# Causal self-attention split into two 64-query halves: masks, query tile layout, score/softmax shapes, probability transpose, and a duplicated value tile for the AV product

A Trainium2 kernel in Tile, reviewed for correctness before it was run.

## The reference

~~~python
import numpy as np
import jax
import jax.numpy as jnp
def _softmax(x, axis=-1):
    return jax.nn.softmax(x, axis=axis)
def _gelu(x):
    return jax.nn.gelu(x, approximate=True)
def _silu(x):
    return jax.nn.silu(x)
def _sigmoid(x):
    return jax.nn.sigmoid(x)
def _layernorm(x, axis=-1, eps=1e-05):
    m = jnp.mean(x, axis=axis, keepdims=True)
    v = jnp.var(x, axis=axis, keepdims=True)
    return (x - m) / jnp.sqrt(v + eps)
def _scatter_add(tgt, idx, src, axis=0):
    return tgt.at[idx].add(src)
def _segment_sum(src, seg, n):
    return jax.ops.segment_sum(src, seg, n)
kernel_name = 'mk_decoder_preln_d1_seqx_r8_2d640b'
def setup_inputs(seed: int=0):
    np.random.seed(seed)
    _w = jnp.asarray
    def _rec_inputs():
        import jax
        import jax.numpy as jnp
        _rk = jax.random.key(seed)
        x = 0.0001212 + 1 * jax.random.normal(jax.random.fold_in(_rk, 1), (8, 128, 512), jnp.float32)
        _lenS = 128 - jax.random.randint(jax.random.fold_in(_rk, 7), (8,), 0, max(1, 128 // 4) + 1, jnp.int32)
        _lenS2 = 128 - jax.random.randint(jax.random.fold_in(_rk, 8), (8,), 0, max(1, 128 // 4) + 1, jnp.int32)
        _ctx_4096P = jax.random.normal(jax.random.fold_in(_rk, 11), (8, 16, 512), jnp.float32)
        _ctx_4096c = jax.random.dirichlet(jax.random.fold_in(_rk, 511), 0.3 * jnp.ones((16,), jnp.float32), (8, 128))
        _ctx_4096t = jnp.einsum('bsk,bkd->bsd', _ctx_4096c, _ctx_4096P)
        _ctx_4096t = _ctx_4096t * jax.lax.rsqrt(jnp.mean(jnp.square(_ctx_4096t)) + 1e-12) * 0.953939
        ctx_4096 = -0.000125008 + 0.999885 * (_ctx_4096t + 0.3 * jax.random.normal(jax.random.fold_in(_rk, 611), (8, 128, 512), jnp.float32))
        return (x, ctx_4096)
    x, ctx_4096 = _rec_inputs()
    def _L0_attn_setup():
        import jax, jax.numpy as jnp
        import numpy as np
        NUM_HEADS = 32
        NUM_KV_HEADS = 8
        HEAD_DIM = 128
        key = jax.random.key(seed)
        ks = jax.random.split(key, 5)
        B, S, H = (2, 256, 512)
        Dq = NUM_HEADS * HEAD_DIM
        Dkv = NUM_KV_HEADS * HEAD_DIM
        return {'hidden_states': jax.random.normal(ks[0], (B, S, H), jnp.float32), 'w_q': jax.random.normal(ks[1], (H, Dq), jnp.float32) * 0.02, 'w_k': jax.random.normal(ks[2], (H, Dkv), jnp.float32) * 0.02, 'w_v': jax.random.normal(ks[3], (H, Dkv), jnp.float32) * 0.02, 'w_o': jax.random.normal(ks[4], (Dq, H), jnp.float32) * 0.02}
    _L0_attn_all = _L0_attn_setup()
    _L0_attn_in = {k: v for k, v in _L0_attn_all.items() if k in ('w_q', 'w_k', 'w_v', 'w_o')}
    del _L0_attn_all
    def _L0_xattn_setup():
        import jax, jax.numpy as jnp
        import numpy as np
        N, C, S = (16, 64, 512)
        rng = jax.random.key(seed)
        k1, k2, k3 = jax.random.split(rng, 3)
        return {'key': jax.random.normal(k1, (N, C, S), dtype=jnp.float32), 'value': jax.random.normal(k2, (N, C, S), dtype=jnp.float32), 'query': jax.random.normal(k3, (N, C, S), dtype=jnp.float32)}
    _L0_xattn_all = _L0_xattn_setup()
    _L0_xattn_in = {k: v for k, v in _L0_xattn_all.items() if k in ()}
    del _L0_xattn_all
    def _L0_ffn_setup():
        import jax, jax.numpy as jnp
        import numpy as np
        HIDDEN = 512
        INTER = 1376
        GROUPSIZE = 128
        PACK = 8
        def dequant_gptq(qweight, scales, zeros, groupsize):
            K = qweight.shape[0] * PACK
            N = qweight.shape[1]
            k = jnp.arange(K)
            q = qweight[k // PACK, :] >> (k % PACK * 4)[:, None] & 15
            n = jnp.arange(N)
            z = zeros[:, n // PACK] >> (n % PACK * 4)[None, :] & 15
            s = scales.astype(jnp.float32)
            zp = (z.astype(jnp.float32) + 1.0) * s
            g = k // groupsize
            return q.astype(jnp.float32) * s[g] - zp[g]
        key = jax.random.key(seed)
        ks = jax.random.split(key, 11)
        imax = 2147483647
        G_h = HIDDEN // GROUPSIZE
        G_i = (INTER + GROUPSIZE - 1) // GROUPSIZE
        x = (jax.random.normal(ks[0], (2, 256, HIDDEN), dtype=jnp.float32) * 0.5).astype(jnp.float16)
        return {'x': x, 'gate_qweight': jax.random.randint(ks[1], (HIDDEN // PACK, INTER), 0, imax, dtype=jnp.int32), 'gate_scales': (jax.random.uniform(ks[2], (G_h, INTER), dtype=jnp.float32) * 0.01 + 0.001).astype(jnp.float16), 'gate_zeros': jax.random.randint(ks[3], (G_h, INTER // PACK), 0, imax, dtype=jnp.int32), 'up_qweight': jax.random.randint(ks[4], (HIDDEN // PACK, INTER), 0, imax, dtype=jnp.int32), 'up_scales': (jax.random.uniform(ks[5], (G_h, INTER), dtype=jnp.float32) * 0.01 + 0.001).astype(jnp.float16), 'up_zeros': jax.random.randint(ks[6], (G_h, INTER // PACK), 0, imax, dtype=jnp.int32), 'down_qweight': jax.random.randint(ks[7], (INTER // PACK, HIDDEN), 0, imax, dtype=jnp.int32), 'down_scales': (jax.random.uniform(ks[8], (G_i, HIDDEN), dtype=jnp.float32) * 0.01 + 0.001).astype(jnp.float16), 'down_zeros': jax.random.randint(ks[9], (G_i, HIDDEN // PACK), 0, imax, dtype=jnp.int32)}
    _L0_ffn_all = _L0_ffn_setup()
    _L0_ffn_in = {k: v for k, v in _L0_ffn_all.items() if k in ('gate_qweight', 'gate_scales', 'gate_zeros', 'up_qweight', 'up_scales', 'up_zeros', 'down_qweight', 'down_scales', 'down_zeros')}
    del _L0_ffn_all
    return {'x': x, 'ctx_4096': ctx_4096, 'L0_attn_w_q': _L0_attn_in['w_q'], 'L0_attn_w_k': _L0_attn_in['w_k'], 'L0_attn_w_v': _L0_attn_in['w_v'], 'L0_attn_w_o': _L0_attn_in['w_o'], 'L0_ffn_gate_qweight': _L0_ffn_in['gate_qweight'], 'L0_ffn_gate_scales': _L0_ffn_in['gate_scales'], 'L0_ffn_gate_zeros': _L0_ffn_in['gate_zeros'], 'L0_ffn_up_qweight': _L0_ffn_in['up_qweight'], 'L0_ffn_up_scales': _L0_ffn_in['up_scales'], 'L0_ffn_up_zeros': _L0_ffn_in['up_zeros'], 'L0_ffn_down_qweight': _L0_ffn_in['down_qweight'], 'L0_ffn_down_scales': _L0_ffn_in['down_scales'], 'L0_ffn_down_zeros': _L0_ffn_in['down_zeros']}
def reference(x, ctx_4096, L0_attn_w_q, L0_attn_w_k, L0_attn_w_v, L0_attn_w_o, L0_ffn_gate_qweight, L0_ffn_gate_scales, L0_ffn_gate_zeros, L0_ffn_up_qweight, L0_ffn_up_scales, L0_ffn_up_zeros, L0_ffn_down_qweight, L0_ffn_down_scales, L0_ffn_down_zeros):
    import jax
    import jax.numpy as jnp
    def _L0_attn_ref(hidden_states, w_q, w_k, w_v, w_o):
        import jax, jax.numpy as jnp
        import numpy as np
        NUM_HEADS = 32
        NUM_KV_HEADS = 8
        HEAD_DIM = 128
        B, S, _ = hidden_states.shape
        Hq, Hkv, D = (NUM_HEADS, NUM_KV_HEADS, HEAD_DIM)
        g = Hq // Hkv
        scale = D ** (-0.5)
        q = (hidden_states @ w_q).reshape(B, S, Hkv, g, D)
        k = (hidden_states @ w_k).reshape(B, S, Hkv, D)
        v = (hidden_states @ w_v).reshape(B, S, Hkv, D)
        scores = jnp.einsum('bqhgd,bkhd->bhgqk', q, k) * scale
        causal = jnp.tril(jnp.ones((S, S), dtype=bool))
        scores = jnp.where(causal, scores, -jnp.inf)
        probs = jax.nn.softmax(scores.astype(jnp.float32), axis=-1).astype(q.dtype)
        attn = jnp.einsum('bhgqk,bkhd->bqhgd', probs, v)
        attn = attn.reshape(B, S, Hq * D)
        return attn @ w_o
    def _L0_xattn_ref(key, value, query):
        import jax, jax.numpy as jnp
        import numpy as np
        N, C, S = (16, 64, 512)
        KC = key.shape[1]
        sim = jnp.einsum('ncs,nds->ncd', key, query) * KC ** (-0.5)
        sim = jax.nn.softmax(sim, axis=1)
        context = jnp.einsum('ncd,nds->ncs', sim, value)
        return context
    def _L0_ffn_ref(x, gate_qweight, gate_scales, gate_zeros, up_qweight, up_scales, up_zeros, down_qweight, down_scales, down_zeros):
        import jax, jax.numpy as jnp
        import numpy as np
        HIDDEN = 512
        INTER = 1376
        GROUPSIZE = 128
        PACK = 8
        def dequant_gptq(qweight, scales, zeros, groupsize):
            K = qweight.shape[0] * PACK
            N = qweight.shape[1]
            k = jnp.arange(K)
            q = qweight[k // PACK, :] >> (k % PACK * 4)[:, None] & 15
            n = jnp.arange(N)
            z = zeros[:, n // PACK] >> (n % PACK * 4)[None, :] & 15
            s = scales.astype(jnp.float32)
            zp = (z.astype(jnp.float32) + 1.0) * s
            g = k // groupsize
            return q.astype(jnp.float32) * s[g] - zp[g]
        B, S, H = x.shape
        x2 = x.reshape(-1, H).astype(jnp.float32)
        Wg = dequant_gptq(gate_qweight, gate_scales, gate_zeros, GROUPSIZE)
        Wu = dequant_gptq(up_qweight, up_scales, up_zeros, GROUPSIZE)
        Wd = dequant_gptq(down_qweight, down_scales, down_zeros, GROUPSIZE)
        gate = x2 @ Wg
        up = x2 @ Wu
        inter = gate * jax.nn.sigmoid(gate) * up
        out = (inter @ Wd).astype(jnp.float16)
        return out.reshape(B, S, H)
    x = x + _L0_attn_ref(_layernorm(x, axis=-1), L0_attn_w_q, L0_attn_w_k, L0_attn_w_v, L0_attn_w_o)
    x = x + _L0_xattn_ref(ctx_4096, ctx_4096, _layernorm(x, axis=-1))
    x = x + _L0_ffn_ref(_layernorm(x, axis=-1), L0_ffn_gate_qweight, L0_ffn_gate_scales, L0_ffn_gate_zeros, L0_ffn_up_qweight, L0_ffn_up_scales, L0_ffn_up_zeros, L0_ffn_down_qweight, L0_ffn_down_scales, L0_ffn_down_zeros)
    return x
_drawn_inputs = setup_inputs
def setup_inputs(seed=0):
    import zlib
    import numpy as np
    out = dict(_drawn_inputs(seed))
    spreads = {}
    factors = {}
    for name, (base, spread) in spreads.items():
        noise = np.random.default_rng([zlib.crc32(name.encode()), seed]).standard_normal(out[name].shape)
        drawn = base * np.exp(spread * noise) if base else spread * noise
        out[name] = jnp.asarray(drawn.astype(out[name].dtype))
    for name, factor in factors.items():
        out[name] = (out[name] * factor).astype(out[name].dtype)
    return out
~~~

## The kernel before

This version passed the check below.

~~~python
from contextlib import ExitStack
import concourse.bass as bass
import concourse.tile as tile
from concourse import mybir
from concourse.masks import make_identity
from concourse._compat import with_exitstack
F32 = mybir.dt.float32
F32R = mybir.dt.float32r
F16 = mybir.dt.float16
BF16 = mybir.dt.bfloat16
I32 = mybir.dt.int32
I8 = mybir.dt.int8
AF = mybir.ActivationFunctionType
ALU = mybir.AluOpType
PSUM = bass.MemoryType.PSUM
P = 128
B = 8
H = 512
KT = 4
NG = 8
GH = 4
NH = 32
HB = 4
TH = 512
INTER = 1376
NFT = 11
EPS = 1e-5
SCALE = 128 ** -0.5
BIG = 3.0e38
NEG = -1.0e37
TINY = 1.0e-20
HSCALE = 2.0**11
ASCALE = 2.0
WNORM = 2.0**10
ONORM = 2.0**15
PSCALE = 2.0**6
ROOT = 2.0**-104
NF_POOL = {"g": (0, 1, 2, 3, 4, 9, 10), "u": (0, 1, 2, 3, 4)}
@with_exitstack
def tile_decoder(
    ctx: ExitStack,
    tc: tile.TileContext,
    x: bass.AP,
    cx: bass.AP,
    wq: bass.AP,
    wk: bass.AP,
    wv: bass.AP,
    wo: bass.AP,
    gq: bass.AP,
    gs: bass.AP,
    gz: bass.AP,
    uq: bass.AP,
    us: bass.AP,
    uz: bass.AP,
    dq: bass.AP,
    dsc: bass.AP,
    dz: bass.AP,
    out: bass.AP,
):
    nc = tc.nc
    def pool(name, bufs=1, **kw):
        return tc.alloc_tile_pool(name=name, bufs=bufs, **kw)
    const = pool("const")
    xres = pool("xres")
    small = pool("small", 4)
    nqp = pool("nq")
    dram = pool("dram", space=bass.MemoryType.DRAM)
    ident = const.tile([P, P], F32, name="ident")
    make_identity(nc, ident)
    mask = const.tile([P, P], F32, name="mask")
    nc.gpsimd.memset(mask, 0.0)
    nc.gpsimd.affine_select(
        mask, mask, [[-1, P]], ALU.is_ge, NEG, base=0, channel_multiplier=1
    )
    mhalf = const.tile([P, 1], F32, name="mhalf")
    nc.vector.memset(mhalf, -0.5)
    sh = const.tile([P, 1], I32, name="sh")
    nc.gpsimd.iota(sh, [[0, 1]], base=0, channel_multiplier=1)
    nc.vector.tensor_scalar(sh, sh, 7, 2, ALU.bitwise_and, ALU.logical_shift_left)
    xr = [xres.tile([P, H], F32, name=f"xr{b}", tag=f"xr{b}") for b in range(B)]
    def split(hi, lo, src, lo_eng=None):
        a = nc.scalar.copy(hi, src)
        if hi.dtype == F32R:
            hi = hi.bitcast(F32)
        b = (lo_eng or nc.vector).tensor_tensor(lo, src, hi, ALU.subtract)
        return a, b
    def issue_after(later, earlier):
        tc.add_manual_dep(
            later.ins,
            earlier.ins.name,
            mybir.DependencyInfo(mybir.DependencyClass.NoSync, mybir.DependencyReason.DATA),
            reason="pace",
        )
    def mm3(ps, parts, start=True, stop=True):
        n = len(parts)
        for i, (lh, ll, rh, rl) in enumerate(parts):
            nc.tensor.matmul(ps, lh, rh, start=start and i == 0, stop=False)
            nc.tensor.matmul(ps, lh, rl, start=False, stop=False)
            nc.tensor.matmul(ps, ll, rh, start=False, stop=stop and i == n - 1)
    def layernorm(dst, src, scale=1.0):
        st = small.tile([P, 6], F32, name="st", tag="st")
        mv = small.tile([P, 2], F32, name="mv", tag="mv")
        first = nc.vector.bn_stats(st, src)
        nc.vector.bn_aggr(mv, st)
        rs = small.tile([P, 1], F32, name="rs", tag="rs")
        nc.vector.tensor_scalar(
            rs, mv[:, 1:2], EPS, scale**-2, ALU.add, ALU.mult
        )
        rstd = small.tile([P, 1], F32, name="rstd", tag="rstd")
        power = nc.gpsimd.tensor_tensor(rstd, rs, mhalf, ALU.pow)
        last = nc.vector.tensor_scalar(
            dst, src, mv[:, 0:1], rstd, ALU.subtract, ALU.mult
        )
        return first, power, last
    psum = pool("psum", space=PSUM)
    BANKS = {"j": 2, "s": 2, "a": 2, "o": 2}
    def bank(tag, shape, name):
        return psum.tile(shape, F32, name=name, tag=tag, bufs=BANKS[tag])
    wop = pool("wo", 8)
    work = pool("work", 2)
    vp = pool("v", 8)
    kp = pool("k", 2)
    qp = pool("q", 8)
    rawp = pool("raw", 2)
    hp = pool("hT", side="right")
    wqp = pool("wq", 8, side="right")
    wkp = pool("wk", 2, side="right")
    wvp = pool("wv", 1, side="right")
    deqp = pool("deq", 1, side="right")
    hT = [
        [hp.tile([P, KT, TH], F16, name=f"hT{p}{h}", tag=f"hT{p}{h}") for h in range(2)]
        for p in "hl"
    ]
    ones = const.tile([P, P], BF16, name="ones")
    nc.vector.memset(ones, 2.0)
    wq_t, wk_t, wv_t, wo_t = {}, {}, {}, {}
    q_t, k_t, v_t = {}, {}, {}
    raw_t = {}
    sc_t = {}
    soft_t = {}
    pace = {}
    unsc_t = {}
    def fetch_wq(g, pieces=((0, GH),)):
        src = wq[:, g * TH : (g + 1) * TH].rearrange("(kt p) d -> p kt d", p=P)
        raw_t["q", g] = raw = rawp.tile([P, KT, TH], F32, name="rawq", tag="rawq")
        for a, b in pieces:
            nc.sync.dma_start(raw[:, :, a * P : b * P], src[:, :, a * P : b * P])
    def fetch_wk(g):
        raw_t["k", g] = raw = rawp.tile([P, KT, P], F32, name="rawk", tag="rawk")
        nc.sync.dma_start(
            raw, wk[:, g * P : (g + 1) * P].rearrange("(kt p) d -> p kt d", p=P)
        )
    def fetch_wv(pr):
        raw_t["v", pr] = raw = rawp.tile(
            [P, KT, 2 * P], F32, name="rawv", tag="rawv", bufs=1
        )
        nc.sync.dma_start(
            raw, wv[:, pr * 2 * P : (pr + 1) * 2 * P].rearrange("(kt p) d -> p kt d", p=P)
        )
    def fetch_wo(g):
        raw_t["o", g] = raw = rawp.tile([P, GH, H], F32, name="rawo", tag="rawo")
        nc.sync.dma_start(
            raw, wo[g * TH : (g + 1) * TH, :].rearrange("(j p) c -> p j c", p=P)
        )
    def sumsq(kind, g, i, j, n=1):
        raw = raw_t[kind, g]
        if kind == "q":
            view = raw[:, :, j * P : (j + 1) * P]
        elif kind in "kv":
            view = raw
        else:
            view = raw[:, i * GH // n : (i + 1) * GH // n, :]
        key = "ss", kind, g
        if key not in raw_t:
            cols = GH if kind == "q" else n
            raw_t[key] = small.tile([P, cols], F32, name="ss" + kind, tag="ss" + kind)
        col = j if kind == "q" else i
        junk = work.tile([P, 2 * TH], BF16, name="junk", tag="junk", bufs=1)
        free = view.shape[1] * view.shape[2]
        ins = nc.scalar.activation(
            junk[:, :free].rearrange("p (a t) -> p a t", a=view.shape[1]),
            view,
            AF.Square,
            accum_out=raw_t[key][:, col : col + 1],
        )
        if pace:
            issue_after(ins, pace["exp"])
        return ins
    def scales(kind, g, cols=None):
        ss = raw_t["ss", kind, g]
        n = ss.shape[1]
        c0, c1 = cols or (0, n)
        m = c1 - c0
        sb = small.tile([P, m], BF16, name="sb", tag=f"sb{m}")
        nc.vector.tensor_copy(sb, ss[:, c0:c1])
        ps = bank("a", [P, GH], "ps_n")
        w = m if kind == "q" else 1
        if w == m:
            nc.tensor.matmul(ps[:, :w], ones, sb, start=True, stop=True)
        else:
            for i in range(m):
                nc.tensor.matmul(
                    ps[:, :1], ones, sb[:, i : i + 1], start=i == 0, stop=i == m - 1
                )
        norm = ONORM if kind == "o" else WNORM
        r = small.tile([P, w], F32, name="r", tag=f"r{w}")
        nc.vector.tensor_scalar(
            r.bitcast(I32),
            ps[:, :w].bitcast(I32),
            0x7F000000,
            1,
            ALU.bitwise_and,
            ALU.logical_shift_right,
        )
        nc.vector.tensor_scalar(r, r, ROOT, 2.0**64 / norm, ALU.max, ALU.mult)
        if (kind, g) not in sc_t:
            sc_t[kind, g] = small.tile(
                [P, GH if kind == "q" else 1], F32, name="sc" + kind, tag="sc" + kind
            )
        sc = sc_t[kind, g]
        nc.vector.reciprocal(sc[:, c0:c1] if kind == "q" else sc, r)
    def soft_scale(g):
        t = small.tile([P, GH], F32, name="soft", tag="soft")
        nc.vector.tensor_scalar(
            t, sc_t["q", g], sc_t["k", g], -(ASCALE**2) / SCALE, ALU.mult, ALU.mult
        )
        nc.vector.reciprocal(t, t)
        soft_t[g] = t
    def out_scale(g):
        t = small.tile([P, 1], F32, name="unsc", tag="unsc")
        nc.vector.tensor_scalar(
            t, sc_t["v", g // 2], sc_t["o", g], ASCALE, ALU.mult, ALU.mult
        )
        nc.vector.reciprocal(t, t)
        unsc_t[g] = t
    def convert(hi, lo, raw, sc, direct=False):
        if direct:
            a = nc.scalar.activation(hi, raw, AF.Copy, scale=sc)
            b = nc.vector.scalar_tensor_tensor(lo, raw, sc, hi, ALU.mult, ALU.subtract)
            return a, b
        wide = sc
        while len(wide.shape) < len(raw.shape):
            wide = wide.unsqueeze(2)
        a = nc.gpsimd.tensor_tensor(
            raw, raw, wide.to_broadcast(list(raw.shape)), ALU.mult
        )
        if pace:
            issue_after(a, pace["mul"])
        b, c = split(hi, lo, raw, nc.gpsimd)
        return a, b, c
    def prep_wq(g, j, direct=False):
        hi = wqp.tile([P, KT, P], F16, name="wqh", tag="wqh")
        lo = wqp.tile([P, KT, P], F16, name="wql", tag="wql")
        wq_t[g * GH + j] = hi, lo
        raw = raw_t["q", g][:, :, j * P : (j + 1) * P]
        return convert(hi, lo, raw, sc_t["q", g][:, j : j + 1], direct)
    def prep_wk(g, direct=False):
        hi = wkp.tile([P, KT, P], F16, name="wkh", tag="wkh")
        lo = wkp.tile([P, KT, P], F16, name="wkl", tag="wkl")
        wk_t[g] = hi, lo
        return convert(hi, lo, raw_t["k", g], sc_t["k", g], direct)
    def prep_wv(pr, i):
        hi = wvp.tile([P, 2, 2 * P], F16, name="wvh", tag=f"wvh{i}")
        lo = wvp.tile([P, 2, 2 * P], F16, name="wvl", tag=f"wvl{i}")
        wv_t[pr, i] = hi, lo
        convert(hi, lo, raw_t["v", pr][:, 2 * i : 2 * i + 2, :], sc_t["v", pr])
    def prep_wo(g, j):
        hi = wop.tile([P, H], F16, name="woh", tag="woh")
        lo = wop.tile([P, H], F16, name="wol", tag="wol")
        wo_t[g * GH + j] = hi, lo
        convert(hi, lo, raw_t["o", g][:, j, :], sc_t["o", g])
    def transpose4(src, tag):
        ps = bank(tag, [P, KT, P], "ps_x")
        for k in range(KT):
            nc.tensor.transpose(ps[:, k, :], src[:, k * P : (k + 1) * P], ident)
        return ps
    def load_h(b, tag="s"):
        half, bb = divmod(b, HB)
        h1 = work.tile([P, H], F32, name="h1", tag=tag, bufs=3 if tag == "s" else 1)
        ln = layernorm(h1, xr[b], ASCALE)
        ps = transpose4(h1, "o")
        cs = slice(bb * P, (bb + 1) * P)
        return ln + split(hT[0][half][:, :, cs], hT[1][half][:, :, cs], ps)
    def proj(ps, w, half, cs):
        wh, wl = w
        mm3(
            ps,
            [
                (wh[:, k, :], wl[:, k, :], hT[0][half][:, k, cs], hT[1][half][:, k, cs])
                for k in range(KT)
            ],
        )
    def proj_q(g, half, j, pieces=(slice(0, TH),)):
        ps = bank("j", [P, TH], "ps_q")
        qh = qp.tile([P, TH], F16, name="qh", tag="qh")
        ql = qp.tile([P, TH], F16, name="ql", tag="ql")
        q_t[g, half, j] = qh, ql
        for cs in pieces:
            proj(ps[:, cs], wq_t[g * GH + j], half, cs)
            split(qh[:, cs], ql[:, cs], ps[:, cs])
            yield
    def proj_k(g, half, pieces=((0, HB),)):
        ps = bank("j", [P, HB, P], "ps_k")
        k2 = kp.tile([P, HB, 2, P], F16, name="k2", tag="k2")
        k_t[g, half] = k2
        for b0, b1 in pieces:
            cs = slice(b0 * P, b1 * P)
            proj(ps[:, b0:b1, :].rearrange("p b t -> p (b t)"), wk_t[g], half, cs)
            split(k2[:, b0:b1, 0, :], k2[:, b0:b1, 1, :], ps[:, b0:b1, :])
            yield
    def proj_v(pr, b):
        half, bb = divmod(b, HB)
        cs = slice(bb * P, (bb + 1) * P)
        ps = bank("j", [P, 2 * P], "ps_v")
        parts = []
        for k in range(KT):
            wh, wl = wv_t[pr, k // 2]
            parts.append(
                (
                    hT[0][half][:, k, cs],
                    hT[1][half][:, k, cs],
                    wh[:, k % 2, :],
                    wl[:, k % 2, :],
                )
            )
        mm3(ps, parts)
        vh = vp.tile([P, 2 * P], F16, name="vh", tag="vh")
        vl = vp.tile([P, 2 * P], F16, name="vl", tag="vl")
        nc.scalar.activation(vh, ps, AF.Copy, scale=1.0 / PSCALE)
        nc.vector.scalar_tensor_tensor(
            vl, ps, 1.0 / PSCALE, vh, ALU.mult, ALU.subtract
        )
        v_t[pr, b] = vh, vl
    def softmax_rows(s, nheads, reduce, mul_eng, scale=None):
        negm = small.tile([P, nheads], F32, name="negm", tag="negm")
        sums = small.tile([P, nheads], F32, name="sums", tag="sums")
        rec = small.tile([P, nheads], F32, name="rec", tag="rec")
        for j in range(nheads):
            reduce(j, negm[:, j : j + 1])
        for j in range(nheads):
            exp = nc.scalar.activation(
                s[:, j, :],
                s[:, j, :],
                AF.Exp,
                bias=negm[:, j : j + 1],
                scale=-1.0,
                accum_out=sums[:, j : j + 1],
            )
        nc.vector.reciprocal(rec, sums)
        if scale is not None:
            mul_eng.tensor_scalar(rec, rec, scale, None, ALU.mult)
        mul = mul_eng.tensor_tensor(
            s, s, rec.unsqueeze(2).to_broadcast([P, nheads, P]), ALU.mult
        )
        return exp, mul
    def run(gen):
        for _ in gen:
            pass
    st_p = {}
    st_a = {}
    paces = {}
    def att_s(g, b):
        half, bb = divmod(b, HB)
        k2 = k_t[g, half]
        kh, kl = k2[:, bb, 0, :], k2[:, bb, 1, :]
        cs = slice(bb * P, (bb + 1) * P)
        ps = bank("s", [P, GH, P], "ps_sc")
        for j in range(GH):
            qh, ql = q_t[g, half, j]
            mm3(ps[:, j, :], [(qh[:, cs], ql[:, cs], kh, kl)])
        s = work.tile([P, GH, P], F32, name="s", tag="s", bufs=3)
        def reduce(j, negm):
            nc.vector.tensor_tensor_reduce(
                s[:, j, :],
                ps[:, j, :],
                mask,
                soft_t[g][:, j : j + 1],
                BIG,
                ALU.add,
                ALU.min,
                negm,
            )
        paces[g, b] = softmax_rows(s, GH, reduce, nc.gpsimd, PSCALE)
        rows = s.rearrange("p a t -> p (a t)")
        pb = work.tile([P, 2, GH * P], F16, name="pb", tag="pb")
        split(pb[:, 0, :], pb[:, 1, :], rows, nc.gpsimd)
        pt = work.tile([P, 2, GH, P], F16, name="pt", tag="pt", bufs=3)
        nc.sync.dma_start_transpose(
            pt.rearrange("p a j t -> p (a j) t"), pb.rearrange("p a t -> p (a t)")
        )
        st_p[g, b] = pt
    def att_v(g, b):
        pt = st_p.pop((g, b))
        th, tl = (pt[:, k, :, :].rearrange("p j t -> p (j t)") for k in range(2))
        vh, vl = v_t[g // 2, b]
        cs = slice((g % 2) * P, (g % 2 + 1) * P)
        ps = bank("a", [P, GH * P], "ps_at")
        mm3(ps, [(vh[:, cs], vl[:, cs], th, tl)])
        ah = work.tile([P, GH * P], F16, name="ah", tag="ah")
        al = work.tile([P, GH * P], F16, name="al", tag="al")
        split(ah, al, ps)
        st_a[g, b] = ah, al
    def att_o(g, b):
        ah, al = st_a.pop((g, b))
        ps = bank("o", [P, H], "ps_o")
        parts = []
        for j in range(GH):
            wh, wl = wo_t[g * GH + j]
            js = slice(j * P, (j + 1) * P)
            parts.append((ah[:, js], al[:, js], wh, wl))
        mm3(ps, parts)
        return nc.vector.scalar_tensor_tensor(
            xr[b], ps, unsc_t[g], xr[b], ALU.mult, ALU.add
        )
    sF = {}
    n8 = {
        "g": nqp.tile([P, KT, INTER], I8, name="n8g"),
        "u": nqp.tile([P, KT, INTER], I8, name="n8u"),
        "d": nqp.tile([P, NFT, H], I8, name="n8d"),
    }
    quant = {
        "g": (gq, gz, gs, KT, INTER),
        "u": (uq, uz, us, KT, INTER),
        "d": (dq, dz, dsc, NFT, H),
    }
    sT = {}
    rT = {}
    def col_scales(m, after):
        _, _, src, ngr, n = quant[m]
        nt = (n + P - 1) // P
        sT[m] = nqp.tile([P, nt, ngr], F32, name="sT" + m)
        nc.gpsimd.memset(sT[m], 1.0)
        ps = bank("j", [P, nt, ngr], "ps_st")
        for c0 in range(0, n, H):
            cw = min(n - c0, H)
            s16 = deqp.tile([P, 2 * H], F16, name="s16", tag="qr", bufs=2)
            nc.sync.dma_start(s16[:ngr, :cw], src[:, c0 : c0 + cw])
            s32 = deqp.tile([P, H], F32, name="s32", tag="qr", bufs=2)
            issue_after(nc.vector.tensor_copy(s32[:ngr, :cw], s16[:ngr, :cw]), after)
            for k in range(0, cw, P):
                w = min(P, cw - k)
                nc.tensor.transpose(
                    ps[:w, (c0 + k) // P, :], s32[:ngr, k : k + w], ident[:ngr, :ngr]
                )
        full = n // P
        nc.scalar.copy(sT[m][:, :full, :], ps[:, :full, :])
        if full < nt:
            w = n - full * P
            nc.scalar.copy(sT[m][:w, full, :], ps[:w, full, :])
        rT[m] = nqp.tile([P, nt, ngr], F32, name="rT" + m)
        nc.vector.tensor_scalar(rT[m], sT[m], 0.0, TINY, ALU.is_equal, ALU.mult)
        nc.vector.tensor_tensor(sT[m], sT[m], rT[m], ALU.add)
        nc.vector.reciprocal(rT[m], sT[m])
        if m != "d":
            sF[m] = nqp.tile([P, nt, 1], F32, name="sF" + m)
            nc.vector.tensor_scalar(
                sF[m], sT[m][:, :, ngr - 1 :], 1.0 / HSCALE, None, ALU.mult
            )
        nc.vector.tensor_tensor(
            rT[m][:, :, : ngr - 1], sT[m][:, :, : ngr - 1], rT[m][:, :, 1:], ALU.mult
        )
    zrow = {"g": 0, "u": KT, "d": 2 * KT}
    NZ = 2 * KT + NFT
    zt = {}
    def zeros_load():
        zw = deqp.tile([NZ, INTER // 8], I32, name="zw", tag="zw")
        nc.gpsimd.memset(zw, 0)
        zt["w"] = zw
        for m in "gud":
            _, zsrc, _, ngr, n = quant[m]
            nc.sync.dma_start(zw[zrow[m] : zrow[m] + ngr, : n // 8], zsrc)
    def zeros(es, after):
        if "z" not in zt:
            zt["z"] = deqp.tile([NZ, INTER // 8, 8], I32, name="z", tag="z")
        for e in es:
            ins = nc.vector.tensor_scalar(
                zt["z"][:, :, e],
                zt["w"],
                4 * e,
                15,
                ALU.logical_shift_right,
                ALU.bitwise_and,
            )
            issue_after(ins, after)
    def zeros_store():
        zt["d"] = dram.tile([NZ, INTER], I32, name="zd")
        nc.sync.dma_start(zt["d"], zt["z"].rearrange("p a e -> p (a e)"))
    def dequant(m, g, c0, c1, after):
        qsrc = quant[m][0]
        n = c1 - c0
        rows = min(16, qsrc.shape[0] - g * 16)
        p = rows * 8
        qr = deqp.tile([P, H], I32, name="qr", tag="qr", bufs=2)
        nc.sync.dma_start(
            qr[:p, :n],
            qsrc[g * 16 : g * 16 + rows, c0:c1]
            .rearrange("r n -> r () n")
            .to_broadcast([rows, 8, n]),
        )
        zi = deqp.tile([P, H], I32, name="zi", tag="zi", bufs=2)
        row = zrow[m] + g
        nc.sync.dma_start(
            zi[:p, :n],
            zt["d"][row : row + 1, c0:c1].to_broadcast([p, n]),
        )
        qi = deqp.tile([P, H], I32, name="qi", tag="qi", bufs=1)
        ins = nc.vector.tensor_scalar(
            qi[:p, :n], qr[:p, :n], sh[:p], 15, ALU.logical_shift_right, ALU.bitwise_and
        )
        issue_after(ins, after)
        nc.vector.scalar_tensor_tensor(
            n8[m][:p, g, c0:c1], qi[:p, :n], -1.0, zi[:p, :n], ALU.add, ALU.subtract
        )
    chunks = []
    for m in "gud":
        _, _, _, ngr, n = quant[m]
        for g in range(ngr):
            for c0 in range(0, n, H):
                chunks.append((m, g, c0, min(n, c0 + H)))
    def load_x(b):
        nc.sync.dma_start(xr[b], x[b])
    load_x(0)
    fetch_wk(0)
    load_x(1)
    fetch_wq(0, ((0, 1), (1, GH)))
    load_x(2)
    load_x(3)
    fetch_wv(0)
    for b in range(HB, B):
        load_x(b)
    fetch_wo(0)
    fetch_wq(1)
    fetch_wk(1)
    halves = (slice(0, P), slice(P, 2 * P), slice(2 * P, 4 * P))
    kgen = proj_k(0, 0, ((0, 1), (1, 2), (2, 4)))
    qgen = proj_q(0, 0, 0, halves)
    ln0 = load_h(0, "s")
    sumsq("k", 0, 0, 0)
    scales("k", 0)
    ln1 = load_h(1, "s")
    sumsq("q", 0, 0, 0)
    scales("q", 0, (0, 1))
    prep_wk(0, True)
    next(kgen)
    ln2 = load_h(2, "s")
    ln3 = load_h(3, "h1")
    issue_after(ln1[0], ln0[2])
    issue_after(ln2[0], ln1[2])
    issue_after(ln2[2], ln1[4])
    issue_after(ln3[2], ln1[4])
    prep_wq(0, 0, True)
    next(qgen)
    next(kgen)
    next(qgen)
    next(kgen)
    next(qgen)
    warm = const.tile([P, TH], BF16, name="warm")
    nc.vector.memset(warm, 0.0)
    ps = bank("a", [P, TH], "ps_w")
    for _ in range(12):
        nc.tensor.matmul(ps, warm[:, :P], warm, start=True, stop=True)
    for j in range(1, GH):
        issue_after(sumsq("q", 0, 0, j), ln1[3])
    scales("q", 0, (1, GH))
    soft_scale(0)
    for j in range(1, GH):
        prep_wq(0, j, j < 2)
        run(proj_q(0, 0, j))
    sumsq("v", 0, 0, 0)
    scales("v", 0)
    prep_wv(0, 0)
    prep_wv(0, 1)
    att_s(0, 0)
    for b in range(HB):
        proj_v(0, b)
    for i in range(2):
        sumsq("o", 0, i, 0, 2)
    scales("o", 0)
    out_scale(0)
    for b in range(HB, B):
        ln = load_h(b, "h1" if b % 2 else "s")
        issue_after(ln[0], ln3[4])
    for j in range(GH):
        prep_wo(0, j)
    for j in range(GH):
        sumsq("q", 1, 0, j)
    sumsq("k", 1, 0, 0)
    scales("q", 1)
    scales("k", 1)
    soft_scale(1)
    fl = {}
    xt = {"x": "j", "s": "j", "o": "j"}
    def x0(b):
        c = xa.tile([P, H], F32, name="c", tag="c")
        nc.sync.dma_start(c, cx[b])
        ch = xa.tile([P, H], F32R, name="ch", tag="ch")
        cl = xa.tile([P, H], F32R, name="cl", tag="cl")
        split(ch, cl, c, nc.gpsimd)
        psc = transpose4(c, xt["x"])
        c2 = xa.tile([P, KT, 2, P], F32R, name="c2", tag="c2", bufs=1)
        split(c2[:, :, 0, :], c2[:, :, 1, :], psc)
        fl["c", b] = ch, cl, c2
    def xA(b):
        h2 = xa.tile([P, H], F32, name="h2", tag="h", bufs=1)
        layernorm(h2, xr[b])
        psq = transpose4(h2, xt["x"])
        qh = xa.tile([P, KT, P], F32R, name="xqh", tag="xqh")
        ql = xa.tile([P, KT, P], F32R, name="xql", tag="xql", bufs=1)
        split(qh, ql, psq)
        fl["q", b] = qh, ql
    def xB(b):
        ch, cl, c2 = fl["c", b]
        qh, ql = fl.pop(("q", b))
        pss = bank(xt["s"], [P, 1, 2 * P], "ps_xs")
        for k in range(KT):
            rhs = c2[:, k, :, :].rearrange("p a t -> p (a t)")
            nc.tensor.matmul(pss[:, 0, :], qh[:, k, :], rhs, start=k == 0, stop=False)
            nc.tensor.matmul(pss[:, 0, :], ql[:, k, :], rhs, start=False, stop=k == KT - 1)
        s = xa.tile([P, 1, P], F32, name="xs", tag="xs")
        nc.scalar.copy(s, pss[:, :, P : 2 * P])
        def reduce(j, negm):
            nc.vector.tensor_tensor_reduce(
                s[:, 0, :], pss[:, 0, 0:P], s[:, 0, :], -SCALE, BIG, ALU.add, ALU.min, negm
            )
        softmax_rows(s, 1, reduce, nc.vector)
        ph = xa.tile([P, P], F32R, name="xph", tag="xph")
        pl_ = xa.tile([P, P], F32R, name="xpl", tag="xpl")
        split(ph, pl_, s[:, 0, :])
        fl["p", b] = ph, pl_
    def xC(b):
        ch, cl, c2 = fl.pop(("c", b))
        ph, pl_ = fl.pop(("p", b))
        pso = bank(xt["o"], [P, H], "ps_xo")
        mm3(pso, [(ph, pl_, ch, cl)])
        nc.vector.tensor_tensor(xr[b], pso, xr[b], ALU.add)
    units = [(g, h) for g in range(NG - 2) for h in range(2)]
    units += [(NG - 2, 0), (NG - 1, 0), (NG - 2, 1), (NG - 1, 1)]
    steps = [(g, h * HB + bb) for g, h in units for bb in range(HB)]
    XATT = len(steps) - 2 * HB
    def projects_v(u):
        return u < len(units) and units[u][0] % 2 == 0
    free = [
        i for i in range(8, XATT) if not (projects_v(i // HB + 1) and i % HB in (1, 2))
    ]
    chunk_steps = free[: len(chunks)]
    assert len(chunk_steps) == len(chunks)
    x_steps = {
        1: lambda: (x0(0), xA(0)),
        2: lambda: (xB(0), x0(1), xA(1)),
        3: lambda: (xC(0), xB(1), x0(2), xA(2)),
        4: lambda: (xC(1), xB(2), x0(3), xA(3)),
        5: lambda: (xC(2), xB(3), h3_load(0), h3_load(1)),
        6: lambda: (xC(3), h3_load(2), x0(4)),
        7: lambda: (h3_load(3), xA(4)),
    }
    nf = {}
    def nf_load(m, t):
        w = min(P, INTER - t * P)
        if t < 5:
            nf[m, t] = wqp.tile(
                [P, KT, P], F16, name="nf", tag={"g": "wqh", "u": "wql"}[m]
            )
        else:
            nf[m, t] = wop.tile(
                [P, KT, P], F16, name="nf", tag={"g": "woh", "u": "wol"}[m]
            )
        eng = nc.gpsimd.tensor_copy if t in NF_POOL[m] else nc.scalar.copy
        eng(nf[m, t][:, :, :w], n8[m][:, :, t * P : t * P + w])
    h3 = {}
    def h3_load(b, tag="j"):
        half, bb = divmod(b, HB)
        if bb == 0:
            h3[half] = [
                hp.tile([P, KT, TH], F16, name=f"h3{p}", tag=f"hT{p}{half}") for p in "hl"
            ]
        t = xa.tile([P, H], F32, name="h3", tag="h", bufs=1)
        layernorm(t, xr[b], HSCALE)
        ps = transpose4(t, tag)
        cs = slice(bb * P, (bb + 1) * P)
        split(h3[half][0][:, :, cs], h3[half][1][:, :, cs], ps)
    def proj_piece(u, j):
        if u >= len(units):
            return
        g, half = units[u]
        if j == 0:
            run(proj_k(g, half))
        run(proj_q(g, half, j))
        if projects_v(u) and j in (1, 2):
            for q in range(2):
                proj_v(g // 2, half * HB + (j - 1) * 2 + q)
    todo = {}
    def at(step, *fs):
        todo.setdefault(max(step, 0), []).extend(fs)
    for g in range(1, NG):
        u0 = units.index((g, 0))
        c = HB * (u0 - 2)
        if g > 1:
            m = c - HB
            at(m, lambda g=g: (fetch_wq(g), fetch_wk(g)))
            at(m + 1, lambda g=g: (sumsq("q", g, 0, 0), sumsq("q", g, 0, 1)))
            at(m + 2, lambda g=g: (sumsq("q", g, 0, 2), sumsq("q", g, 0, 3)))
            at(m + 2, lambda g=g: sumsq("k", g, 0, 0))
            at(m + 3, lambda g=g: (scales("q", g), scales("k", g), soft_scale(g)))
        for j in range(GH):
            at(c + j, lambda g=g, j=j: prep_wq(g, j))
        at(c + 1, lambda g=g: prep_wk(g))
        c = HB * (u0 - 1)
        m = c - HB
        at(m, lambda g=g: fetch_wo(g))
        at(m + 1, lambda g=g: sumsq("o", g, 0, 0, 2))
        at(m + 2, lambda g=g: sumsq("o", g, 1, 0, 2))
        at(m + 3, lambda g=g: (scales("o", g), out_scale(g)))
        for j in range(GH):
            at(c + j, lambda g=g, j=j: prep_wo(g, j))
        if g % 2 == 0:
            c = HB * (u0 - 3)
            at(c - 2, lambda g=g: fetch_wv(g // 2))
            at(c - 1, lambda g=g: sumsq("v", g // 2, 0, 0))
            at(c, lambda g=g: scales("v", g // 2))
            at(c + 2, lambda g=g: prep_wv(g // 2, 0))
            at(c + 3, lambda g=g: prep_wv(g // 2, 1))
    proj_piece(1, 0)
    prev = None
    for i, (g, b) in enumerate(steps):
        u, bb = divmod(i, HB)
        half = b // HB
        if i == XATT + 1:
            for pl in (deqp, wvp, wkp):
                pl.release()
            xa = pool("xa", 2, side="right", reuse_waits="tile")
        if i + 1 < len(steps):
            att_s(*steps[i + 1])
        proj_piece(*divmod(i + 1 + HB, HB))
        if prev is not None:
            paced = att_o(*prev)
        att_v(g, b)
        pace["exp"], pace["mul"] = paces.pop((g, b))
        for f in todo.pop(i, ()):
            f()
        if 3 <= i < 6:
            col_scales("gud"[i - 3], paced)
        if i == 1:
            zeros_load()
        if 3 <= i < 7:
            zeros((2 * (i - 3), 2 * (i - 3) + 1), paced)
        if i == 7:
            zeros_store()
        if i in chunk_steps:
            dequant(*chunks[chunk_steps.index(i)], paced)
        if i - XATT in x_steps:
            x_steps[i - XATT]()
        for t in range(9):
            if i == XATT + (t + 1 if t < 5 else t - 1):
                nf_load("g", t)
                nf_load("u", t)
        prev = (g, b)
    att_o(*prev)
    for pl in (rawp, qp, kp, vp, work):
        pl.release()
    fw = pool("fw", reuse_waits="tile")
    fp = pool("fp", 2, reuse_waits="tile")
    ring = ["j", "s", "o"]
    count = [0, 0]
    class Chain:
        def __init__(self, rounds, w, ratios, parts, finish, act=None):
            self.rounds, self.w, self.ratios = rounds, w, ratios
            self.parts, self.finish, self.act = parts, finish, act
        def emit(self, r):
            if r == 0:
                count[0] += 1
                self.ps = bank(ring[count[0] % 3], [P, TH], "ps_c")
            ps = self.ps[: self.w]
            lh, rh, rl = self.parts(r)
            nc.tensor.matmul(ps, lh, rh, start=r == 0, stop=False, skip_group_check=r > 0)
            nc.tensor.matmul(ps, lh, rl, start=False, stop=True, skip_group_check=r > 0)
            if r == self.rounds - 1:
                self.finish(ps)
                return
            sc = self.ratios[: self.w, r : r + 1]
            count[1] += 1
            act = count[1] % 2 if self.act is None or r < 8 else self.act
            if act:
                nc.scalar.activation(ps, ps, AF.Copy, scale=sc)
            else:
                nc.vector.tensor_scalar(ps, ps, sc, None, ALU.mult)
    sg_t = {}
    it_t = {}
    def gate_up(half, t, m):
        w = min(P, INTER - t * P)
        def parts(g):
            hh, hl = h3[half]
            return nf[m, t][:, g, :w], hh[:, g, :], hl[:, g, :]
        def finish(ps):
            sc = sF[m][:w, t, :]
            if m == "g":
                sg = fp.tile([P, TH], F32, name="sg", tag="sg")
                nc.scalar.activation(sg[:w], ps, AF.Silu, scale=sc)
                sg_t[half, t] = sg
                return
            sg = sg_t.pop((half, t))
            pr = fp.tile([P, TH], F32, name="pr", tag="pr")
            nc.vector.scalar_tensor_tensor(pr[:w], ps, sc, sg[:w], ALU.mult, ALU.mult)
            ih = fw.tile([P, TH], F32R, name="ih", tag="ih", bufs=NFT)
            il = fw.tile([P, TH], F32R, name="il", tag="il", bufs=NFT)
            split(ih[:w], il[:w], pr[:w], nc.gpsimd if t % 2 or half == 0 else nc.vector)
            it_t[half, t] = ih, il
        return Chain(KT, w, rT[m][:, t, :], parts, finish)
    nd_t = {}
    def down_w(g):
        w = min(P, INTER - g * P)
        nd_t[g] = fw.tile([P, H], F32R, name="nfd", tag="nfd", bufs=NFT)
        for c in range(0, H, H // 2):
            cs = slice(c, c + H // 2)
            nc.gpsimd.tensor_copy(nd_t[g][:w, cs], n8["d"][:w, g, cs])
    def down(half, ct):
        cs = slice(ct * P, (ct + 1) * P)
        def parts(g):
            w = min(P, INTER - g * P)
            ih, il = it_t[half, g]
            return nd_t[g][:w, cs], ih[:w], il[:w]
        def finish(ps):
            o = late[0].tile([P, TH], F32, name="oT", tag="oT", bufs=4)
            sc = sT["d"][:, ct, NFT - 1 : NFT]
            if ct % 2:
                nc.scalar.activation(o, ps, AF.Copy, scale=sc)
            else:
                nc.vector.tensor_scalar(o, ps, sc, None, ALU.mult)
            pt = bank("a", [P, HB, P], "ps_f")
            for bb in range(HB):
                nc.tensor.transpose(pt[:, bb, :], o[:, bb * P : (bb + 1) * P], ident)
            o16 = late[0].tile([P, HB, P], F16, name="o16", tag="o16", bufs=2)
            nc.scalar.copy(o16, pt)
            ob = late[0].tile([P, HB, P], F32, name="ob", tag="ob", bufs=2)
            for bb in range(HB):
                b = half * HB + bb
                nc.vector.tensor_tensor(
                    ob[:, bb, :], xr[b][:, cs], o16[:, bb, :], ALU.add
                )
            nc.sync.dma_start(
                out[half * HB : (half + 1) * HB, :, cs].rearrange("b p c -> p b c"), ob
            )
        return Chain(NFT, P, rT["d"][:, ct, :], parts, finish, ct % 2 if half else None)
    xt.update(x="a", s="a", o="a")
    late = []
    def free_xa():
        xa.release()
        late.append(pool("late", side="right", reuse_waits="tile"))
    NC = 2 * NFT
    events = []
    D0, G1 = NC, NC + NFT
    D1 = G1 + NC
    for half, (gs_, ds_) in enumerate([(0, D0), (G1, D1)]):
        for c in range(NC):
            ch = gate_up(half, c // 2, "gu"[c % 2])
            for r in range(KT):
                events.append((gs_ + c + r, 1, c, lambda ch=ch, r=r: ch.emit(r)))
        for ct in range(KT):
            ch = down(half, ct)
            for r in range(NFT):
                st = ct * (0.5 if half else 1)
                events.append((ds_ + st + r, 1, NC + ct, lambda ch=ch, r=r: ch.emit(r)))
    xs = [
        lambda: (xB(4), x0(5), xA(5)),
        lambda: (xC(4), xB(5)),
        lambda: (x0(6), xA(6), h3_load(4, "a")),
        lambda: (xC(5), xB(6)),
        lambda: (x0(7), xA(7), h3_load(5, "a")),
        lambda: (xC(6), xB(7)),
        lambda: (xC(7), h3_load(6, "a")),
        lambda: h3_load(7, "a"),
        free_xa,
    ]
    for k, f in enumerate(xs):
        events.append((3 * k, 0, 1, f))
    for g in range(NFT):
        events.append((8 + g, 2, 0, lambda g=g: down_w(g)))
    for t in range(9, NFT):
        for k, m in enumerate("gu"):
            events.append((6 + 2 * (t - 9) + k, 2, 0, lambda m=m, t=t: nf_load(m, t)))
    for e in sorted(events, key=lambda e: e[:3]):
        e[3]()
    for pl in (late[0], wqp, hp, fp, fw, wop, psum, dram, nqp, small, xres, const):
        pl.release()
_INS = [
    "x",
    "ctx_4096",
    "L0_attn_w_q",
    "L0_attn_w_k",
    "L0_attn_w_v",
    "L0_attn_w_o",
    "L0_ffn_gate_qweight",
    "L0_ffn_gate_scales",
    "L0_ffn_gate_zeros",
    "L0_ffn_up_qweight",
    "L0_ffn_up_scales",
    "L0_ffn_up_zeros",
    "L0_ffn_down_qweight",
    "L0_ffn_down_scales",
    "L0_ffn_down_zeros",
]
_OUTS = [((8, 128, 512), "float32")]
def kernel(**inputs):
    import numpy as _np
    import concourse.bacc as _bacc
    import concourse.tile as _tile
    from concourse import mybir as _mybir
    from concourse.bass_utils import run_bass_kernel_spmd as _run
    nc = _bacc.Bacc(
        "TRN2", target_bir_lowering=False, num_devices=1, dynamic_dma_scratch_size=1024
    )
    arrays, args = {}, []
    for name in _INS:
        a = _np.ascontiguousarray(inputs[name])
        arrays[f"in_{name}_dram"] = a
        args.append(
            nc.dram_tensor(
                f"in_{name}_dram", a.shape, _mybir.dt.from_np(a.dtype), kind="ExternalInput"
            ).ap()
        )
    for i, (shape, dtype) in enumerate(_OUTS):
        dt = _mybir.dt.from_np(_np.dtype(dtype))
        args.append(nc.dram_tensor(f"out_{i}_dram", shape, dt, kind="ExternalOutput").ap())
    with _tile.TileContext(nc, schedule_with_timeline_sim=True) as tc:
        tile_decoder(tc, *args)
    r = _run(nc, [arrays], core_ids=[0])
    got = tuple(r.results[0][f"out_{i}_dram"] for i in range(len(_OUTS)))
    return got[0]
~~~

## The change

The change skips the causal quarter of the score matrix that is always masked. Queries 0–63 of two heads share the 128 partitions and meet only keys 0–63, while queries 64–127 of two heads meet all 128 keys, so scores, exp and normalisation shrink from 512 to 384 columns per batch and group. The query tiles are stored as (batch, half, head-in-pair, 64) so that each stationary operand is contiguous. For the first half, the high and low fp16 parts of the probabilities are packed into one transposed block, and a value tile with rows 0–63 duplicated on both partition halves multiplies both parts in one matmul.

~~~diff
--- before.py
+++ after.py
@@ -13,8 +13,9 @@
 AF = mybir.ActivationFunctionType
 ALU = mybir.AluOpType
 PSUM = bass.MemoryType.PSUM
 P = 128
+HQ = 64
 B = 8
 H = 512
 KT = 4
 NG = 8
@@ -66,13 +67,24 @@
     nqp = pool("nq")
     dram = pool("dram", space=bass.MemoryType.DRAM)
     ident = const.tile([P, P], F32, name="ident")
     make_identity(nc, ident)
-    mask = const.tile([P, P], F32, name="mask")
-    nc.gpsimd.memset(mask, 0.0)
-    nc.gpsimd.affine_select(
-        mask, mask, [[-1, P]], ALU.is_ge, NEG, base=0, channel_multiplier=1
-    )
+    masks = []
+    for k in range(2):
+        m = const.tile([P, (k + 1) * HQ], F32, name=f"mask{k}")
+        nc.gpsimd.memset(m, 0.0)
+        for p0 in (0, HQ):
+            part = m[p0 : p0 + HQ, :]
+            nc.gpsimd.affine_select(
+                part,
+                part,
+                [[-1, (k + 1) * HQ]],
+                ALU.is_ge,
+                NEG,
+                base=k * HQ,
+                channel_multiplier=1,
+            )
+        masks.append(m)
     mhalf = const.tile([P, 1], F32, name="mhalf")
     nc.vector.memset(mhalf, -0.5)
     sh = const.tile([P, 1], I32, name="sh")
     nc.gpsimd.iota(sh, [[0, 1]], base=0, channel_multiplier=1)
@@ -119,9 +131,9 @@
     wop = pool("wo", 8)
     work = pool("work", 2)
     vp = pool("v", 8)
     kp = pool("k", 2)
-    qp = pool("q", 8)
+    qp = pool("q", 5)
     rawp = pool("raw", 2)
     hp = pool("hT", side="right")
     wqp = pool("wq", 8, side="right")
     wkp = pool("wk", 2, side="right")
@@ -224,9 +236,15 @@
         nc.vector.tensor_scalar(
             t, sc_t["q", g], sc_t["k", g], -(ASCALE**2) / SCALE, ALU.mult, ALU.mult
         )
         nc.vector.reciprocal(t, t)
-        soft_t[g] = t
+        two = small.tile([P, GH // 2], F32, name="soft2", tag="soft2")
+        for i in range(2):
+            rows = slice(i * HQ, (i + 1) * HQ)
+            nc.vector.tensor_copy(
+                two[rows], t[rows].rearrange("p (a i) -> p a i", i=2)[:, :, i]
+            )
+        soft_t[g] = two
     def out_scale(g):
         t = small.tile([P, 1], F32, name="unsc", tag="unsc")
         nc.vector.tensor_scalar(
             t, sc_t["v", g // 2], sc_t["o", g], ASCALE, ALU.mult, ALU.mult
@@ -291,14 +309,21 @@
             ],
         )
     def proj_q(g, half, j, pieces=(slice(0, TH),)):
         ps = bank("j", [P, TH], "ps_q")
-        qh = qp.tile([P, TH], F16, name="qh", tag="qh")
-        ql = qp.tile([P, TH], F16, name="ql", tag="ql")
-        q_t[g, half, j] = qh, ql
+        if j % 2 == 0:
+            q_t[g, half, j // 2] = [
+                qp.tile([P, HB, 2, 2, HQ], F16, name="q" + p, tag="q" + p) for p in "hl"
+            ]
+        hi, lo = q_t[g, half, j // 2]
         for cs in pieces:
             proj(ps[:, cs], wq_t[g * GH + j], half, cs)
-            split(qh[:, cs], ql[:, cs], ps[:, cs])
+            bs = slice(cs.start // P, cs.stop // P)
+            split(
+                hi[:, bs, :, j % 2, :],
+                lo[:, bs, :, j % 2, :],
+                ps[:, cs].rearrange("p (b a t) -> p b a t", a=2, t=HQ),
+            )
             yield
     def proj_k(g, half, pieces=((0, HB),)):
         ps = bank("j", [P, HB, P], "ps_k")
         k2 = kp.tile([P, HB, 2, P], F16, name="k2", tag="k2")
@@ -329,31 +354,32 @@
         nc.scalar.activation(vh, ps, AF.Copy, scale=1.0 / PSCALE)
         nc.vector.scalar_tensor_tensor(
             vl, ps, 1.0 / PSCALE, vh, ALU.mult, ALU.subtract
         )
-        v_t[pr, b] = vh, vl
-    def softmax_rows(s, nheads, reduce, mul_eng, scale=None):
-        negm = small.tile([P, nheads], F32, name="negm", tag="negm")
-        sums = small.tile([P, nheads], F32, name="sums", tag="sums")
-        rec = small.tile([P, nheads], F32, name="rec", tag="rec")
-        for j in range(nheads):
-            reduce(j, negm[:, j : j + 1])
-        for j in range(nheads):
+        vd = vp.tile([P, 2 * P], F16, name="vd", tag="vd")
+        for p0 in (0, HQ):
+            nc.sync.dma_start(vd[p0 : p0 + HQ, :], vh[0:HQ, :])
+        v_t[pr, b] = vh, vl, vd
+    def softmax_rows(views, reduce, mul_eng, scale=None):
+        n = len(views)
+        negm = small.tile([P, n], F32, name="negm", tag="negm")
+        sums = small.tile([P, n], F32, name="sums", tag="sums")
+        rec = small.tile([P, n], F32, name="rec", tag="rec")
+        for j, v in enumerate(views):
+            reduce(j, v, negm[:, j : j + 1])
+        for j, v in enumerate(views):
             exp = nc.scalar.activation(
-                s[:, j, :],
-                s[:, j, :],
+                v,
+                v,
                 AF.Exp,
                 bias=negm[:, j : j + 1],
                 scale=-1.0,
                 accum_out=sums[:, j : j + 1],
             )
         nc.vector.reciprocal(rec, sums)
         if scale is not None:
             mul_eng.tensor_scalar(rec, rec, scale, None, ALU.mult)
-        mul = mul_eng.tensor_tensor(
-            s, s, rec.unsqueeze(2).to_broadcast([P, nheads, P]), ALU.mult
-        )
-        return exp, mul
+        return exp, rec
     def run(gen):
         for _ in gen:
             pass
     st_p = {}
@@ -362,44 +388,61 @@
     def att_s(g, b):
         half, bb = divmod(b, HB)
         k2 = k_t[g, half]
         kh, kl = k2[:, bb, 0, :], k2[:, bb, 1, :]
-        cs = slice(bb * P, (bb + 1) * P)
-        ps = bank("s", [P, GH, P], "ps_sc")
-        for j in range(GH):
-            qh, ql = q_t[g, half, j]
-            mm3(ps[:, j, :], [(qh[:, cs], ql[:, cs], kh, kl)])
-        s = work.tile([P, GH, P], F32, name="s", tag="s", bufs=3)
-        def reduce(j, negm):
+        ps = bank("s", [P, 6, HQ], "ps_sc")
+        s = work.tile([P, 6, HQ], F32, name="s", tag="s", bufs=3)
+        cols = [slice(0, 1), slice(1, 2), slice(2, 4), slice(4, 6)]
+        def flat(t, c):
+            return t[:, c, :].rearrange("p a t -> p (a t)")
+        for j, c in enumerate(cols):
+            k, pair = divmod(j, 2)
+            qh, ql = (
+                q[:, bb, k, :, :].rearrange("p i t -> p (i t)")
+                for q in q_t[g, half, pair]
+            )
+            n = (k + 1) * HQ
+            mm3(flat(ps, c), [(qh, ql, kh[:, :n], kl[:, :n])])
+        def reduce(j, view, negm):
             nc.vector.tensor_tensor_reduce(
-                s[:, j, :],
-                ps[:, j, :],
-                mask,
-                soft_t[g][:, j : j + 1],
+                view,
+                flat(ps, cols[j]),
+                masks[j // 2],
+                soft_t[g][:, j % 2 : j % 2 + 1],
                 BIG,
                 ALU.add,
                 ALU.min,
                 negm,
             )
-        paces[g, b] = softmax_rows(s, GH, reduce, nc.gpsimd, PSCALE)
-        rows = s.rearrange("p a t -> p (a t)")
-        pb = work.tile([P, 2, GH * P], F16, name="pb", tag="pb")
-        split(pb[:, 0, :], pb[:, 1, :], rows, nc.gpsimd)
-        pt = work.tile([P, 2, GH, P], F16, name="pt", tag="pt", bufs=3)
-        nc.sync.dma_start_transpose(
-            pt.rearrange("p a j t -> p (a j) t"), pb.rearrange("p a t -> p (a t)")
-        )
+        exp, rec = softmax_rows([flat(s, c) for c in cols], reduce, nc.gpsimd, PSCALE)
+        for k in range(2):
+            v = s[:, 2 * k : 2 + 4 * k, :].rearrange("p (a i) t -> p a (i t)", a=2)
+            mul = nc.gpsimd.tensor_tensor(
+                v,
+                v,
+                rec[:, 2 * k : 2 * k + 2].unsqueeze(2).to_broadcast([P, 2, (k + 1) * HQ]),
+                ALU.mult,
+            )
+        paces[g, b] = exp, mul
+        pb = work.tile([P, 6, P], F16, name="pb", tag="pb")
+        high = s[:, 2:6, :].rearrange("p (a i) t -> p a (i t)", a=2)
+        split(pb[:, 2:4, :], pb[:, 4:6, :], high, nc.gpsimd)
+        split(pb[:, 0:2, :HQ], pb[:, 0:2, HQ:], s[:, 0:2, :], nc.gpsimd)
+        pt = work.tile([P, 6, P], F16, name="pt", tag="pt", bufs=3)
+        nc.sync.dma_start_transpose(pt, pb.rearrange("p a t -> p (a t)"))
         st_p[g, b] = pt
     def att_v(g, b):
         pt = st_p.pop((g, b))
-        th, tl = (pt[:, k, :, :].rearrange("p j t -> p (j t)") for k in range(2))
-        vh, vl = v_t[g // 2, b]
+        vh, vl, vd = v_t[g // 2, b]
         cs = slice((g % 2) * P, (g % 2 + 1) * P)
-        ps = bank("a", [P, GH * P], "ps_at")
-        mm3(ps, [(vh[:, cs], vl[:, cs], th, tl)])
+        ps = bank("a", [P, GH, P], "ps_at")
+        first, last = ps[:, :, :HQ], ps[:, :, HQ:]
+        nc.tensor.matmul(first, vd[:, cs], pt[:, 0:2, :], start=True, stop=False)
+        nc.tensor.matmul(first, vl[:HQ, cs], pt[:HQ, 0:2, :], start=False, stop=True)
+        mm3(last, [(vh[:, cs], vl[:, cs], pt[:, 2:4, :], pt[:, 4:6, :])])
         ah = work.tile([P, GH * P], F16, name="ah", tag="ah")
         al = work.tile([P, GH * P], F16, name="al", tag="al")
-        split(ah, al, ps)
+        split(ah, al, ps.rearrange("p j t -> p (j t)"))
         st_a[g, b] = ah, al
     def att_o(g, b):
         ah, al = st_a.pop((g, b))
         ps = bank("o", [P, H], "ps_o")
@@ -617,13 +660,16 @@
             nc.tensor.matmul(pss[:, 0, :], qh[:, k, :], rhs, start=k == 0, stop=False)
             nc.tensor.matmul(pss[:, 0, :], ql[:, k, :], rhs, start=False, stop=k == KT - 1)
         s = xa.tile([P, 1, P], F32, name="xs", tag="xs")
         nc.scalar.copy(s, pss[:, :, P : 2 * P])
-        def reduce(j, negm):
+        def reduce(j, view, negm):
             nc.vector.tensor_tensor_reduce(
-                s[:, 0, :], pss[:, 0, 0:P], s[:, 0, :], -SCALE, BIG, ALU.add, ALU.min, negm
-            )
-        softmax_rows(s, 1, reduce, nc.vector)
+                view, pss[:, 0, 0:P], view, -SCALE, BIG, ALU.add, ALU.min, negm
+            )
+        _, rec = softmax_rows([s[:, 0, :]], reduce, nc.vector)
+        nc.vector.tensor_tensor(
+            s[:, 0, :], s[:, 0, :], rec.to_broadcast([P, P]), ALU.mult
+        )
         ph = xa.tile([P, P], F32R, name="xph", tag="xph")
         pl_ = xa.tile([P, P], F32R, name="xpl", tag="xpl")
         split(ph, pl_, s[:, 0, :])
         fl["p", b] = ph, pl_
~~~

## The check

The check is the build for the chip, then a run in the instruction-level simulator with its race detector on. The run must end, and the outputs must be finite and agree with the reference within bounds. The ways it can end:

A. it passes
B. a data race: two accesses to the same memory (SBUF, PSUM or DRAM) that nothing orders, a PSUM bank conflict among them
C. a semaphore race: a wait that different increments can meet, or an increment or clear that is not ordered with a wait and can change what the wait sees
D. deadlock or hang: instructions wait on each other for ever, whether the build finds the cycle, the simulator stops, or the run times out
E. NaN or inf turns up in an output or on the way
F. wrong values: finite, but they differ from the reference by more than the check allows
G. a read of memory that was never written or still holds another tile's data, or an access out of bounds
H. the build refuses the kernel: no space, an operand or instruction that the hardware rules do not allow, or a check of the builder such as low-precision accumulation
I. the chip stops the program with an error

## The review, before the run

**Layout and indices.** `proj_q` writes `hi[:, bs, :, j % 2, :]`, shape [P, nb, 2, 64], from the PSUM view `(b a t)`. `att_s` reads `q[:, bb, k, :, :]` as 128 contiguous columns, so score row i*64+t is head 2*pair+i, query k*64+t. With `divmod(j, 2)`, the widths are 64, 64, 128, 128. They match `cols`, `masks[j // 2]` and `kh[:, :n]`. `soft_t[g]` holds the scale of head 2a+i in row half i, column a, which is what `j % 2` selects.

**Masks.** The test is k*64 + p − col ≥ 0 for each 64-row part. This is correct if `affine_select` counts partitions from the start of its operand. If it counted physical partitions, rows 64–127 would be unmasked and values would be wrong. The code relies on the relative reading, which is the natural one for an operand view.

**Probabilities.** `pb` is filled completely: blocks 0:2 by the low/high column halves, 2:4 and 4:6 by the other split. After the transpose, blocks 0:2 hold high parts on partitions 0–63 and low parts on 64–127. `vd` repeats `vh[0:HQ, :]` on both halves, so the first matmul gives vh·th + vh·tl, and the K=64 matmul adds vl·th. Moving order (a, i, t) equals output order (j, t).

**PSUM.** `ps_sc` is 1536 bytes, inside one bank. In `att_v`, the first group closes with `stop=True` before `mm3(last, ...)` starts. The PSUM page of the Trainium skill says a starting matmul clears the bank's written bits but not its data, so the finished first half survives. The accesses to `ps_at` within its bank are kept in program order. The old score code already ran four successive groups in one bank. A K below 128 within an accumulation already occurs in `down`.

**Slots.** The q tags have 5 slots at 2 tiles per unit. Unit 0 is last read by `att_s` at i=2; unit 2's first tile is written at i=3 and its second at i=5. No slot waits on later code. `vd` has 8 slots and `vh`'s lifetime: pair 1 starts at i=12, after pair 0's batches 0–3 end at i=11. `soft2` lives as `soft` did. `pb`, `pt` and `s` keep their rotations; tag `s` stays at 2048 bytes because of `load_h`.

**Space, per partition.** Added: q 4096, `vd` 4096, masks 256, `soft2` 128. Removed: `pb` 1024, `pt` 1536. Net +6016. The main phase rises from about 207.9 KB to about 213.9 KB, and with `xa` to about 216.9 KB (decimal). The SBUF page gives 224 KiB active per partition. The kernel sets `dynamic_dma_scratch_size=1024`, which leaves about 228 KB. It fits, though not under the default scratch.

**Ordering.** The `vd` DMAs read `vh` after the ACT write and precede the matmul as tracked dependencies. Only the sync queue transposes. `paces` still holds an ACT and a GpSimd instruction. In the FFN phase, `fw` and `fp` reuse the released memory with tile waits.

**xB.** `rec.to_broadcast([P, P])` on a [P,1] tile has a precedent in `prep_wo`.

**Numerics.** The dropped scores had probability zero, and the three-product split is kept.

**Least trust.** `nc.tensor.matmul(first, vd[:, cs], pt[:, 0:2, :], ...)` pairs a [P,4,64] output with a [P,2,128] moving operand, and `last` does the same. Counts agree (256), and the strided output cannot be flattened. A builder that compared shapes rather than sizes would refuse it. No earlier matmul here has such a pair. Second is the partition base of `affine_select`.

Chances: A 79%, B 3%, C 1%, D 2%, E 1%, F 6%, G 2%, H 6%, I 0%.

Forecast: A.

## The result

The version passed the check. It also gave the right result on a Trainium2 chip.

## Which parts matter

Each of these was run through the same check:

- the change without its part at lines 394 to 625 (from `th, tl = (pt[:, k, :, :].rearrange("p j t -> p (j t)") for k in range(`) of the kernel before: was refused by the build ("IndexError: too many indices for AP: access pattern is 3-dimensional, but 4 were indexed /   line 965, in kernel: tile_decoder(tc, *args) /   line 777, in tile_decoder: att_v(g, b)")

## Why

The version passed the check and was right on the chip. The riskiest places hold for these reasons.

**Query layout.** `proj_q` writes head j into `hi[:, bs, :, j % 2, :]`, and `att_s` reads `q[:, bb, k, :, :]` as 128 columns. Score row i*64+t is therefore head 2*pair+i, query k*64+t. `soft_scale` follows the same order: `two[rows]` takes every second column of `t`, so rows 0–63 hold the even heads and rows 64–127 the odd ones. Had the writer alone swapped the two middle axes of the tile, the rows would no longer match the masks (not run).

**Masks.** Each 64-row part gets its own `affine_select` with `base=k * HQ`. This is causal in both parts only if the partition count starts at the operand. Counted from physical partition 0, rows 64–127 of the first mask would test 64+t−col ≥ 0, which holds for every column, so the odd heads would see future keys. No line of the kernel settles which reading applies. The correct output supports the relative one.

**Packed probabilities.** The two `split` calls fill all six blocks of `pb`. Blocks 0:2 hold the high part in columns 0–63 and the low part in 64–127, so after the transpose the low part sits on partitions 64–127. `vd` repeats `vh[0:HQ, :]` on both halves, so one matmul gives vh·th + vh·tl. `vl[:HQ, cs]` with `pt[:HQ, 0:2, :]` adds vl·th. Without the `:HQ` limit, the second matmul would also contract the low parts with `vl` rows 64–127, which belong to other keys (not run).

**One bank, two groups.** Both halves of `ps_at` share a bank. The first group ends with `stop=True` before `mm3(last, ...)` starts, and a starting matmul clears written bits but leaves the data outside its own output. On a chip, if `last` had started between the two `first` matmuls, the second of them would have overwritten the vh product (not run).

**Operand shapes.** `first` is [P, 4, 64] and its moving operand is [P, 2, 128]. Both cover 256 columns, and (a, i, t) has the same order as (j, t). The build accepted the pair.

**Slots.** Each unit now uses two q tiles per tag instead of four, each twice as large, and the pool has five slots per tag. Unit 0 is last read by `att_s` at i=2. Unit 2's first tile can take the fifth slot at i=3, and its second needs a slot of unit 0 at i=5. `vd` has eight slots. Pair 1 begins at i=12, after batches 0–3 of pair 0 are last read at i=11.

**Copies into `vd`.** The two DMAs read `vh` after its activation and feed the first matmul. These are tile accesses, so the dependencies are tracked.

**Space.** The net growth is 6016 bytes per partition, and the build found room.

The one run with a part left out kept the new `att_s` and `softmax_rows` with the old `att_v` and the old `xB`; the build stopped in `att_v`. It was refused because `pt[:, k, :, :]` has four indices and the new `pt` has three dimensions. That shows that the producer and the consumer of `pt` must change together. It tests neither the masks, nor the bank order, nor the slot counts. The evidence also does not show whether the kernel became faster.

## On a chip

The version also gave the right result on a Trainium2 chip, so little is left open here. One correct run does not cover every timing of the DMA landings: the Trainium skill's page "DMA: Bandwidth & Descriptors" says that sharing a queue does not order one DMA after another, so the `vd` copies and the transposes rest on waits for their completion semaphores.

## The review in hindsight

The forecast was right. The step that decided it was following one probability from `pb` through the transpose to both matmuls: "the first matmul gives vh·th + vh·tl, and the K=64 matmul adds vl·th. Moving order (a, i, t) equals output order (j, t)." Together with the query layout and the slot counts, this closed the main routes to wrong values and to a slot deadlock.

Two places were left to assumption and marked as such. The matmul with output [P,4,64] and moving operand [P,2,128] was named as least trusted, and the build took it. The partition base of `affine_select` was accepted as "the natural one for an operand view". No line of the code could prove that, and the correct result now supports it.

The space count was worked out with the kernel's own `dynamic_dma_scratch_size=1024`, which was needed: a total above 213 KB would not have fitted under the default 16 KiB reserve, which leaves about 208 KiB.

## What to carry to other kernels

When a tile is repacked, follow one element from its writer through the transpose to every reader. The run with the old `att_v` shows a consumer still on the old layout being refused because it uses more indices than the new tile has dimensions; a consumer whose indices still fit would not give that signal.
When two accumulation groups share a PSUM bank, check that one is finished before the other starts, because a starting matmul clears the written bits of the whole bank, in the 32-partition quadrants that it writes, but not the data outside its own output.
When tiles grow and slots shrink, count the last read against the next first write with loop trips, and redo the bytes per partition with the scratch size that the kernel really sets.
